# A change to a kernel

A Trainium2 kernel in raw Bass. Each change is traced through the code before it is run; then its result is given, and at the end why.

## The inputs

From the reference program:

~~~python
kernel_name = 'mk_dlrm_tower_d1_rec_r8_0800b3'
~~~

The reference program's inputs, by name, type and shape:

~~~text
r_dense_t: float32 [512, 256]
ids: int32 [512, 26]
tbl_0: float32 [1250, 64]
tbl_1: float32 [12500, 64]
tbl_2: float32 [12500, 64]
tbl_3: float32 [1250, 64]
tbl_4: float32 [1000, 64]
tbl_5: float32 [1000, 64]
tbl_6: float32 [12500, 64]
tbl_7: float32 [1250, 64]
tbl_8: float32 [1250, 64]
tbl_9: float32 [1250, 64]
tbl_10: float32 [1000, 64]
tbl_11: float32 [12500, 64]
tbl_12: float32 [1000, 64]
tbl_13: float32 [1000, 64]
tbl_14: float32 [1000, 64]
tbl_15: float32 [125000, 64]
tbl_16: float32 [1250, 64]
tbl_17: float32 [125000, 64]
tbl_18: float32 [1250, 64]
tbl_19: float32 [125000, 64]
tbl_20: float32 [12500, 64]
tbl_21: float32 [12500, 64]
tbl_22: float32 [1000, 64]
tbl_23: float32 [1000, 64]
tbl_24: float32 [12500, 64]
tbl_25: float32 [1000, 64]
W_top1: float32 [768, 512]
b_top1: float32 [512]
W_top2: float32 [512, 256]
b_top2: float32 [256]
W_top3: float32 [256, 1]
L0_rec_Wd: float32 [128, 256]
L0_rec_gd: float32 [128]
L0_rec_bd: float32 [128]
L0_rec_Ws: float32 [128, 64]
L0_rec_gs: float32 [128]
L0_rec_bs: float32 [128]
L0_rec_Wsi: float32 [32, 26]
L0_rec_gsi: float32 [32]
L0_rec_bsi: float32 [32]
L0_rec_Wl: float32 [512, 528]
L0_rec_gl: float32 [512]
L0_rec_bl: float32 [512]
~~~

## The kernel

This version passes the check below. Parts that the changes do not touch are left out, as marked.

~~~python
import numpy as np
import concourse.bass as bass
from concourse import mybir
from contextlib import ExitStack
BATCH = 512
N_SP = 26
D_SP = 64
E = 128
PROJ = 32
D_DENSE = 256
MAXD = 512
DIMS = 384
H1, H2 = 512, 256
EPS = 1e-5
P = 128
TILES = BATCH // P
HALF = P // 2
GROUPS = HALF * N_SP // P
CHUNKS = 4
# ... lines 20 to 22 left out
LAST_OF = [((EX * (m + 1)) * N_SP - 1) // P for m in range(CHUNKS)]
PAIRS = [list(range(0 if m == 0 else LAST_OF[m - 1] + 1, LAST_OF[m] + 1)) for m in range(CHUNKS)]
# ... lines 25 to 27 left out
PAIR_CHUNKS = PROJ // 2 * PROJ // P
EXTRA = 2 + 2 * PROJ
GRAM = 2 + PROJ
DUP = PROJ // 2
ZB = 2 + (GRAM + DUP) * PROJ
def feature_pairs():
    k = 1 + np.arange(PAIR_CHUNKS)[:, None, None] * 4 + np.arange(4)[None, :, None]
    first = np.broadcast_to(np.arange(PROJ)[None, None, :], (PAIR_CHUNKS, 4, PROJ))
    return first.reshape(PAIR_CHUNKS, P), ((first + k) % PROJ).reshape(PAIR_CHUNKS, P), \
        np.broadcast_to(k, first.shape).reshape(PAIR_CHUNKS, P)
def example_order():
    order = np.zeros(P, np.int64)
    for b in range(P):
# ... lines 41 to 47 stand in the diff
    ctx = ExitStack()
    with ctx:
        def sb(name, shape, dt=F32):
            return ctx.enter_context(nc.sbuf_tensor(name, shape, dt))
        def bank(name, cols=512):
            return ctx.enter_context(nc.psum_tensor(name, [P, cols], F32))
        def sem(name):
            return ctx.enter_context(nc.semaphore(name))
        ids_sb = sb("ids_sb", [P, TILES + 1, 2 * GROUPS], I32)
        idx = sb("idx", [P, TILES, 2 * GROUPS], I32)
        rows = sb("rows", [P, GROUPS, 2, D_SP])
        A = sb("setup_a_sb", [P, setup_a.shape[1]])
        B = sb("setup_b_sb", [P, setup_b.shape[1]])
        a_at, b_at = [0], [0]
        def part(of, at, n):
# ... lines 63 to 77 left out
        gl = part(B, b_at, 3)
        bl = part(B, b_at, 3)
        b1 = part(B, b_at, HT)
        b2 = part(B, b_at, H2 // P)
        w3 = part(B, b_at, H2 // P)
        gb = part(B, b_at, 4 * PAIR_CHUNKS).rearrange("p (w c) -> p w c", w=4)
        gb_x = part(B, b_at, 2)[0:PROJ, :]
        hot = part(B, b_at, 3 * PAIR_CHUNKS * EXTRA).rearrange("p (w c n) -> p w c n", w=3, c=PAIR_CHUNKS)
        hot_x = part(B, b_at, 2 * EXTRA)[0:PROJ, :].rearrange("p (w n) -> p w n", w=2)
        ones = sb("ones", [P, P])
        quad = sb("quad", [P, P])
        wsc = sb("wsc", [P, P])
        ws_g = sb("ws_g", [P, E])
        proj = sb("proj", [P, GROUPS, SPAN, PROJ])
        shift_l = sb("shift_l", [9, E], BF16)
# ... lines 93 to 98 stand in the diff
        wx = sb("wx", [PROJ, MAXD])
        wf = sb("wf", [EXTRA, MAXD])
# ... lines 101 to 107 stand in the diff
        wd = sb("wd", [P, 2, E])
        xt = sb("xt", [P, BATCH])
# ... lines 110 to 115 stand in the diff
        q_std = sb("q_std", [P, 4, 2])
        q_inv = sb("q_inv", [P, 4, 2])
        mix = sb("mix", [P, COLS])
        sq = sb("sq", [P, 2 * COLS])
        y_var = sb("y_var", [P, 2 * EX])
        y_std = sb("y_std", [P, 2 * EX])
        y_inv = sb("y_inv", [P, 2 * EX])
        tok = sb("tok", [P, 2, 2 * EX, GRAM])
        grams = sb("grams", [P, GRAM, CHUNKS * SLOTS])
# ... lines 125 to 136 stand in the diff
        p_rt = bank("p_rt")
        p_q = bank("p_q")
        p_mix = bank("p_mix")
        p_y = bank("p_y", 1024)
        p_g = bank("p_g")
        p_a = bank("p_a")
# ... lines 143 to 167 stand in the diff
        def real(t, m=0):
            return not isinstance(t, int) or 0 <= t < TILES
        def n(t, m=0):
            return CHUNKS * t + m + 1
        def free_after(eng, sem, count):
            if not isinstance(count, int) or count > 0:
                eng.wait_ge(sem, count)
        def chunk_cols(g, m):
            lo = max(FIRST_EX[g], EX * m)
            hi = min((P * g + P - 1) // N_SP, EX * m + EX - 1) + 1
            return (lo - EX * m) * PROJ, (hi - EX * m) * PROJ, lo - FIRST_EX[g], hi - FIRST_EX[g]
        @block.sync
        def _(sp):
            sp.dma_start(ids_sb[:, :, :], ids).then_inc(ids_in, 16)
# ... lines 182 to 192 stand in the diff
        @block.gpsimd
        def _(pool):
            pool.wait_ge(ids_in, 16)
            pool.tensor_tensor(idx[:, :, :], ids_sb[:, 0:TILES, :],
                               ids_sb[:, TILES:TILES + 1, :].broadcast_to([P, TILES, 2 * GROUPS]), ALU.add)\
                .then_inc(idx_made, 1)
            pool.wait_ge(idx_made, 1)
            for t in range(TILES):
                for m in range(CHUNKS):
                    if t:
                        pool.wait_ge(mix_done, n(t - 1, min(m + 1, CHUNKS - 1)))
                    for g in PAIRS[m]:
                        for half in range(2):
                            c = half * GROUPS + g
                            pool.indirect_dma_start(
                                out=rows[:, g, half, :], out_offset=None, in_=table,
                                in_offset=bass.IndirectOffsetOnAxis(ap=idx[:, t, c:c + 1], axis=0))\
                                .then_inc(gathered[m], 16)
        @block.tensor
        def _(pe):
            pe.wait_ge(ones_made, 1)
            pe.wait_ge(a_in, 16)
            pe.matmul(p_rt[:, 0:P], centre, ws2, start=True, stop=True)
            pe.matmul(p_rt[:, P:2 * P], ws2, centre, start=True, stop=True).then_inc(ws_centred, 1)
            pe.wait_ge(wsi_ready, 1)
            pe.matmul(p_q[0:9, 0:PROJ], ones[0:N_SP, 0:9], wsi_c[:, :], start=True, stop=True).then_inc(col_sums, 1)
            pe.wait_ge(wsc_ready, 1)
            pe.matmul(p_mix[:, 0:P], wsc[:, :], wsc[:, :], start=True, stop=True).then_inc(ws_ws, 1)
            pe.wait_ge(wd_ready, 1)
            pe.wait_ge(dn_in, 32)
            for k in range(2):
                mm = pe.matmul(p_a[:, :], wd[:, k, :], dn[:, k, :], start=(k == 0), stop=(k == 1))
# ... lines 225 to 250 stand in the diff
                    mm = pe.transpose(p_rt[:, i * P:(i + 1) * P],
                                      rows[:, g, :, :].rearrange("p h d -> p (h d)"), ident)
                mm.then_inc(rt_done, 1)
            def quad_rows(t, m):
                pe.wait_ge(rt_out, n(t, m))
                for i in range(len(PAIRS[m])):
                    mm = pe.matmul(p_q[:, i * P:(i + 1) * P], rows_t[:, i, :], quad[:, :], start=True, stop=True)
                mm.then_inc(q_done, 1)
            def mix_tables(t, m):
                pe.wait_ge(rows_scaled, n(t, m))
                for i, g in enumerate(NEEDS[m]):
                    lo, hi, j0, j1 = chunk_cols(g, m)
                    mm = pe.matmul(p_mix[:, lo:hi], rows[:, g, :, :].rearrange("p h d -> p (h d)"),
                                   proj[:, g, j0:j1, :], start=(i == 0), stop=(i == len(NEEDS[m]) - 1),
                                   skip_group_check=True)
                mm.then_inc(mix_done, 1)
# ... lines 267 to 274 left out
            def token_products(t, m):
# ... lines 276 to 278 left out
                for b in range(2 * EX):
                    j, s = b % 4, (EX // 4) * (b // EX) + b % EX // 4
                    mm = pe.matmul(p_g[32 * j:32 * j + 32, s * GRAM:(s + 1) * GRAM], tok[:, m % 2, b, 2:GRAM],
                                   tok[:, m % 2, b, :], start=True, stop=True)
                mm.then_inc(gram_done, 1)
            def turn_features(t):
                pe.wait_ge(zb_made, t + 1)
                free_after(pe, out_put, t)
                pe.transpose(p_b[0:EXTRA, 0:P], zb[:, 0:EXTRA], ident)
                for c in range(PAIR_CHUNKS):
                    mm = pe.transpose(p_a[:, c * P:(c + 1) * P], zp[:, c * P:(c + 1) * P], ident)
                mm.then_inc(zt_done, 1)
            def interact(t):
                pe.wait_ge(zt_out, t + 1)
                for o in range(4):
                    for c in range(PAIR_CHUNKS):
                        pe.matmul(p_a[:, o * P:(o + 1) * P], wp[:, c, o * P:(o + 1) * P], zt[:, c, :],
                                  start=(c == 0), stop=False)
                    mm = pe.matmul(p_a[:, o * P:(o + 1) * P], wf[:, o * P:(o + 1) * P],
                                   zt[0:EXTRA, PAIR_CHUNKS, :], start=False, stop=True)
                mm.then_inc(zc_done, 1)
            def feature_variance(t):
# ... lines 301 to 312 stand in the diff
                for o in range(H2 // P):
                    for k in range(HT):
                        mm = pe.matmul(p_b[:, o * P:(o + 1) * P], w2[:, k, o * P:(o + 1) * P], h1[:, k, :],
                                       start=(k == 0), stop=(k == HT - 1))
                mm.then_inc(h2_done, 1)
            def top3(t):
                pe.wait_ge(h2_out, t + 1)
                for k in range(H2 // P):
# ... lines 321 to 369 stand in the diff
            act.activation(q_std[:, 0, 0:1], eps, ACT.Sqrt)
            act.wait_ge(x_proj, 1)
            act.activation(x_sq[:, :], p_a[:, :], ACT.Square, scale=float(E) ** -0.5).then_inc(x_squared, 1)
            act.wait_ge(x_var, 1)
            act.activation(x_std[:, :], p_b[:, :], ACT.Sqrt, bias=eps).then_inc(x_rooted, 1)
            def rows_out(t, m):
                act.wait_ge(rt_done, n(t, m))
                w = len(PAIRS[m]) * P
                act.activation(rows_t[:, 0:len(PAIRS[m]), :], p_rt[:, 0:w], ACT.Copy).then_inc(rt_out, 1)
            def mix_move(t, m):
                act.wait_ge(mix_done, n(t, m))
                act.activation(mix[:, :], p_mix[:, :], ACT.Copy).then_inc(mix_out, 1)
            def row_root(t, m):
                act.wait_ge(q_red, n(t, m))
                k = len(PAIRS[m])
                act.activation(q_std[:, 0:k, :], q_var[:, 0:k, :], ACT.Sqrt, bias=eps).then_inc(q_rooted, 1)
            def gram_move(t, m):
# ... lines 387 to 389 left out
                act.activation(grams[:, :, m * SLOTS:(m + 1) * SLOTS].rearrange("p c s -> p s c"),
                               p_g[:, 0:SLOTS * GRAM].rearrange("p (s c) -> p s c", c=GRAM),
                               ACT.Copy).then_inc(gram_out, 1)
            def put_dense_token(t, m):
                if isinstance(t, int):
                    act.wait_ge(x_ready, t + 1)
                src = xt[:, bass.ds(t * P, P)].rearrange("p (j s) -> p s j", j=4)[:, m * SLOTS:(m + 1) * SLOTS, :]
                act.activation(tok[:, m % 2, :, 0].rearrange("p (s j) -> p s j", j=4), src, ACT.Copy)\
                    .then_inc(x_put, 1)
            def square(t, m):
                for half in range(2):
                    act.wait_ge(y_done, 2 * n(t, m) - 1 + half)
                    act.activation(sq[:, half * COLS:(half + 1) * COLS], p_y[:, half * COLS:(half + 1) * COLS],
                                   ACT.Square, scale=float(PROJ) ** -0.5).then_inc(y_squared, 1)
# ... lines 404 to 425 stand in the diff
                    i = act.activation(h2[:, o, :], p_b[:, o * P:(o + 1) * P], ACT.Relu, bias=b2[:, o:o + 1])
                i.then_inc(h2_out, 1)
            def outputs(t):
                act.wait_ge(out_done, t + 1)
# ... lines 430 to 471 stand in the diff
            def done(i):
                steps[0] += 1
                i.then_inc(dve_step, 1)
                dve.wait_ge(dve_step, steps[0])
            dve.memset(ones[:, :], 1.0).then_inc(ones_made, 1)
            dve.memset(tok[:, :, :, 1], 1.0)
            done(dve.memset(zb[:, 1:2], 1.0))
            dve.wait_ge(a_in, 16)
            mean_t, mean_r = small[0:N_SP, 0:1], small[:, 8:8 + GROUPS]
            done(dve.tensor_reduce(mean_t, wsi_t, AX.X, ALU.add))
            done(dve.tensor_scalar(mean_t, mean_t, 1.0 / PROJ, None, ALU.mult))
            dve.tensor_scalar(wsi_c[:, :], wsi_t, mean_t, None, ALU.subtract).then_inc(wsi_ready, 1)
            dve.wait_ge(ws_centred, 1)
            dve.tensor_copy(wsc[:, :], p_rt[:, 0:P]).then_inc(wsc_ready, 1)
            dve.tensor_tensor(ws_g[:, :], p_rt[:, P:2 * P], gs_row, ALU.mult)
            dve.wait_ge(dn_in, 32)
# ... lines 488 to 490 left out
            dve.tensor_tensor(wd[:, :, :], wd[:, :, :], mean_d.unsqueeze(2).broadcast_to([P, 2, E]),
                              ALU.subtract).then_inc(wd_ready, 1)
# ... lines 493 to 496 left out
            def make_proj(g0, g1):
                wide = [P, g1 - g0, SPAN, PROJ]
                dve.tensor_tensor(proj[:, g0:g1, :, :], wsi_rows[:, g0:g1, :].unsqueeze(2).broadcast_to(wide),
                                  own[:, g0:g1, :].unsqueeze(3).broadcast_to(wide), ALU.mult).then_inc(proj_ready, 1)
            make_proj(0, LAST_OF[0] + 1)
            dve.wait_ge(col_sums, 1)
            dve.tensor_copy(split[:, 0, 0:E], bs_row)
            done(dve.tensor_copy(split[:, 0, E:E + PROJ], p_q[0:9, 0:PROJ]))
            dve.wait_ge(ws_ws, 1)
            dve.tensor_tensor(quad[:, :], p_mix[:, 0:P], same_half, ALU.mult).then_inc(quad_ready, 1)
# ... lines 507 to 509 left out
            done(dve.tensor_tensor(split_h[:, 2, :], split[:, 1, :], split_h[:, 1, :], ALU.subtract))
            for lo, hi, at in ((0, E, 0), (E, E + PROJ, 3)):
                here = split[:, 0, lo:hi]
                done(dve.tensor_scalar(here, split_h[:, 0, lo:hi], pick[:, at:at + 1], None, ALU.mult))
                for k in (1, 2):
                    done(dve.scalar_tensor_tensor(out=here, in0=split_h[:, k, lo:hi],
                                                  scalar=pick[:, at + k:at + k + 1], in1=here,
                                                  op0=ALU.mult, op1=ALU.add))
            dve.tensor_copy(shift_l[:, :], split[:, 0, 0:E])
            dve.tensor_copy(shift_r[:, :, :], split[:, 0, E:E + PROJ].unsqueeze(1).broadcast_to([9, EX, PROJ]))\
                .then_inc(shift_ready, 1)
            def dense_token(t):
                at = slice(t * P, (t + 1) * P)
                dve.wait_ge(x_rooted, 1)
# ... lines 524 to 530 stand in the diff
                dve.tensor_tensor(ca, gb[:, 1, :], gb[:, 2, :], ALU.mult)
                dve.tensor_tensor(cc, gb[:, 2, :], gb[:, 3, :], ALU.mult)
                done(dve.tensor_tensor(aa, gb[:, 0, :], gb[:, 1, :], ALU.mult))
                wide = [P, PAIR_CHUNKS, EXTRA]
                done(dve.tensor_tensor(m_sel[:, :, :], hot[:, 0, :, :], ac.unsqueeze(2).broadcast_to(wide), ALU.mult))
                for w, s in ((1, ca), (2, cc)):
                    done(dve.tensor_tensor(m_tmp[:, :, :], hot[:, w, :, :], s.unsqueeze(2).broadcast_to(wide), ALU.mult))
                    done(dve.tensor_tensor(m_sel[:, :, :], m_sel[:, :, :], m_tmp[:, :, :], ALU.add))
                done(dve.tensor_scalar(m_x[:, :], hot_x[:, 0, :], gb_x[:, 0:1], None, ALU.mult))
# ... lines 540 to 565 stand in the diff
                dve.wait_ge(q_done, n(t, m))
                dve.tensor_tensor(prod[:, 0:k, :, :], p_q[:, 0:k * P].rearrange("p (g h d) -> p g h d", h=2, d=D_SP),
                                  here, ALU.mult).then_inc(prod_done, 1)
                dve.wait_ge(prod_done, n(t, m))
                dve.tensor_reduce(q_var[:, 0:k, :], prod[:, 0:k, :, :], AX.X, ALU.add).then_inc(q_red, 1)
# ... lines 571 to 573 left out
                dve.tensor_tensor(here, here, q_inv[:, 0:k, :].unsqueeze(3).broadcast_to([P, k, 2, D_SP]),
                                  ALU.mult).then_inc(rows_scaled, 1)
            def token_variance(t, m):
                for half in range(2):
                    dve.wait_ge(y_squared, 2 * n(t, m) - 1 + half)
                    dve.tensor_reduce(y_var[:, half * EX:(half + 1) * EX],
                                      sq[:, half * COLS:(half + 1) * COLS].rearrange("p (b q) -> p b q", q=PROJ),
                                      AX.X, ALU.add).then_inc(y_red, 1)
# ... lines 582 to 592 left out
            def features(t):
                dve.wait_ge(gram_out, n(t, CHUNKS - 1))
                free_after(dve, zt_done, t)
                dve.transpose(zb[:, 2:2 + GRAM * PROJ], grams[:, :, :].rearrange("p c s -> p (c s)"))\
                    .then_inc(z_turned, 1)
                dve.wait_ge(z_turned, 2 * t + 1)
                dve.tensor_copy(zb[:, 0:1], x_sum[:, bass.ds(t, 1)])
                at = 2 + GRAM * PROJ
                dve.tensor_copy(zb[:, at:at + DUP * PROJ], zb[:, 2 + 2 * PROJ:2 + (2 + DUP) * PROJ])\
                    .then_inc(z_turned, 1)
                dve.wait_ge(z_turned, 2 * t + 2)
                base = zb[:, EXTRA + PROJ:EXTRA + PROJ + 1]
                diagonals = bass.AP(base.tensor, base.offset, [base.ap[0], [PROJ, PROJ // 2], [PROJ + 1, PROJ]])
                dve.tensor_copy(zp[:, :].rearrange("p (k q) -> p k q", q=PROJ), diagonals).then_inc(zb_made, 1)
            def sum_squares(t):
# ... lines 608 to 630 stand in the diff
                    token_variance(*before)
            dve.wait_ge(b_in, 16)
            dense_token(0)
            step(0, 0)
# ... lines 635 to 656 stand in the diff
    x = {k: np.asarray(v) for k, v in inputs.items()}
    tables = [x[f"tbl_{k}"] for k in range(N_SP)]
    table = np.concatenate(tables, axis=0)
    starts = np.cumsum([0] + [t.shape[0] for t in tables[:-1]]).astype(np.int32)
    def cols(*parts):
        out = []
        for p in parts:
            p = np.asarray(p, np.float32).reshape(p.shape[0], -1)
            out.append(np.concatenate([p, np.zeros((P - p.shape[0], p.shape[1]), np.float32)]))
        return np.ascontiguousarray(np.concatenate(out, axis=1))
    def halves(v, k):
        return v.reshape(k, P).T
    flat = np.arange(GROUPS * P).reshape(GROUPS, P)
    of_table, of_example = flat % N_SP, flat // N_SP
    offsets = np.tile(starts[of_table].T, (1, 2))
    ids = x["ids"].reshape(TILES, 2 * GROUPS, P).transpose(2, 0, 1)
    ids = np.ascontiguousarray(np.concatenate([ids, offsets[:, None, :]], axis=1)).astype(np.int32)
# ... lines 674 to 680 left out
    setup_a = cols(eye, eye - np.float32(1 / P), (half_of[:, None] == half_of) / np.float32(E),
# ... lines 682 to 684 left out
    first, second, k = feature_pairs()
# ... lines 686 to 688 left out
    w_pairs = wl_t[i * (i - 1) // 2 + j]
    w_pairs[twice] = 0
    w_pairs = np.ascontiguousarray(w_pairs.transpose(1, 0, 2))
    tok = np.arange(PROJ) + 1
    w_dense_token = np.ascontiguousarray(wl_t[tok * (tok - 1) // 2])
    gsi, bsi = x["L0_rec_gsi"], x["L0_rec_bsi"]
    gb = np.stack([gsi[first], gsi[second], bsi[first], bsi[second]]).transpose(2, 0, 1)
    hot = np.zeros((P, 3, PAIR_CHUNKS, EXTRA), np.float32)
    for c in range(PAIR_CHUNKS):
        hot[np.arange(P), 0, c, 2 + PROJ + first[c]] = 1
        hot[np.arange(P), 1, c, 2 + PROJ + second[c]] = 1
        hot[:, 2, c, 1] = E
    hot_x = np.zeros((PROJ, 2, EXTRA), np.float32)
    hot_x[np.arange(PROJ), 0, 2 + np.arange(PROJ)] = 1
    hot_x[:, 1, 0] = 1
    setup_b = cols(x["L0_rec_gd"][:, None], x["L0_rec_bd"][:, None], halves(x["L0_rec_gl"][:DIMS], 3),
# ... lines 705 to 717 stand in the diff
            for k, v in arrays.items()]
    out = nc.dram_tensor("out_y", (1, BATCH), mybir.dt.float32, kind="ExternalOutput").ap()
    dlrm_tower(nc, *args, out)
    r = run_bass_kernel_spmd(nc, [arrays], core_ids=[0])
    y = r.results[0]["out_y"].reshape(TILES, P)
    got = np.zeros((TILES, P), np.float32)
    got[:, order] = y
    return got.reshape(BATCH, 1)
~~~

## The check

Each version is built for the chip and then run in the instruction-level simulator with its race detector on. The run must end, and the outputs must be finite and agree with the reference within bounds. A version can fail by a data race, a semaphore race, a deadlock, NaN or inf, wrong values, a read of memory that it has not written, or a refusal by the build. The simulator fills memory that was never written with NaN and refuses most reads of bytes that still belong to an earlier tile. The race detector takes semaphore waits and drains, with what follows from them, as order. Queue order serves between TensorE's matmuls and transposes, except in the row-tile case below; on another engine it does not order a compute instruction's write after an earlier compute instruction's read, whatever the distance. It also counts as data races, when nothing orders them, two engines on one PSUM bank and 32-partition quadrant, reads included; two matmuls from different row tiles of one tiling mode into one bank and quadrant; and two Pool instructions in which different Q7 cores both read or both write the same 16 partitions, the cores being counted from each operand's start partition. A wait on an engine's compute instruction covers its earlier compute instructions. Most reads of SBUF or PSUM bytes last written under another tensor's name are refused, padding included.

## Change 1, to the kernel above

~~~diff
--- before.py
+++ after.py
@@ -41,7 +41,7 @@
         half, m, i = b // HALF, b % HALF // EX, b % EX
         order[32 * (i % 4) + SLOTS * m + (EX // 4) * half + i // 4] = b
     return order
-def dlrm_tower(nc, table, ids, setup_a, setup_b, w_pairs, w_dense_token, w_top1, w_top2, dense, w_dense, out):
+def dlrm_tower(nc, table, ids, setup_a, setup_b, w_pairs, w_dense_token, w_top1, w_top1_dense, w_top2, dense, w_dense, out):
     F32, BF16, I32 = mybir.dt.float32, mybir.dt.bfloat16, mybir.dt.int32
     ALU, ACT, AX = mybir.AluOpType, mybir.ActivationFunctionType, mybir.AxisListType
     HT = H1 // P
@@ -93,6 +93,9 @@
         shift_r = sb("shift_r", [9, EX, PROJ], BF16)
         wsi_c = sb("wsi_c", [N_SP, PROJ])
         small = sb("small", [P, 64])
+        ac, ca, cc, aa = (small[:, 32 + 4 * k:36 + 4 * k] for k in range(4))
+        row_sum, less_mean = small[:, 48:52], small[:, 52:56]
+        row_sum_x, less_mean_x = small[0:EXTRA, 56:57], small[0:EXTRA, 57:58]
         split = sb("split", [9, 2, E + PROJ])
         split_h = sb("split_h", [9, 3, E + PROJ], BF16)
         wp = sb("wp", [P, PAIR_CHUNKS, MAXD])
@@ -101,7 +104,8 @@
         m_sel = sb("m_sel", [P, PAIR_CHUNKS, EXTRA])
         m_tmp = sb("m_tmp", [P, PAIR_CHUNKS, EXTRA])
         m_x = sb("m_x", [PROJ, EXTRA])
-        w1 = sb("w1", [P, 5, H1])
+        w1 = sb("w1", [P, 3, H1])
+        w1_d = sb("w1_d", [P, 2, H1])
         w2 = sb("w2", [P, HT, H2])
         bias1 = sb("bias1", [P, HT])
         dn = sb("dn", [P, 2, BATCH])
@@ -110,6 +114,7 @@
         x_sq = sb("x_sq", [P, BATCH])
         x_std = sb("x_std", [P, BATCH])
         x_sum = sb("x_sum", [P, TILES])
+        h1_dense = sb("h1_dense", [P, HT, BATCH])
         rows_t = sb("rows_t", [P, 4, P])
         prod = sb("prod", [P, 4, 2, D_SP])
         q_var = sb("q_var", [P, 4, 2])
@@ -125,12 +130,12 @@
         zb = sb("zb", [P, ZB])
         zp = sb("zp", [P, PAIR_CHUNKS * P])
         zt = sb("zt", [P, PAIR_CHUNKS + 1, P])
+        zc = sb("zc", [P, 4, P])
         z_sq = sb("z_sq", [P, 4, P])
         z_sum = sb("z_sum", [P, P])
         z_std = sb("z_std", [P, P])
         z_inv = sb("z_inv", [P, P])
-        zn = sb("zn", [P, 3, P])
-        dn_t = sb("dn_t", [P, 2, P])
+        h1_pre = sb("h1_pre", [P, HT, P])
         h1 = sb("h1", [P, HT, P])
         h2 = sb("h2", [P, H2 // P, P])
         y_sb = sb("y_sb", [1, BATCH])
@@ -143,25 +148,29 @@
         p_b = bank("p_b")
         def sems(*names):
             return [ctx.enter_context(nc.semaphore(name)) for name in names]
-        ids_in, a_in, b_in, wp_in, w1_in, w2_in, dn_in = sems(
-            "ids_in", "a_in", "b_in", "wp_in", "w1_in", "w2_in", "dn_in")
+        ids_in, a_in, b_in, wp_in, w1_in, w1_d_in, w2_in, dn_in = sems(
+            "ids_in", "a_in", "b_in", "wp_in", "w1_in", "w1_d_in", "w2_in", "dn_in")
         ones_made, tok_ones_made, dve_step, idx_made = sems("ones_made", "tok_ones_made", "dve_step", "idx_made")
-        ws_centred, col_sums, ws_ws, x_proj, x_var, x_squared, x_rooted, extra_done, sums_done = sems(
-            "ws_centred", "col_sums", "ws_ws", "x_proj", "x_var", "x_squared", "x_rooted", "extra_done", "sums_done")
-        wsi_ready, wsc_ready, quad_ready, wd_ready, proj_ready, shift_ready, select_ready, x_ready, wf_ready, \
-            top_ready = sems("wsi_ready", "wsc_ready", "quad_ready", "wd_ready", "proj_ready", "shift_ready",
-                             "select_ready", "x_ready", "wf_ready", "top_ready")
+        ws_centred, col_sums, ws_ws, x_proj, x_var, x_squared, x_rooted, extra_done, sums_done, bias_done = sems(
+            "ws_centred", "col_sums", "ws_ws", "x_proj", "x_var", "x_squared", "x_rooted", "extra_done", "sums_done",
+            "bias_done")
+        wsi_ready, wsc_ready, quad_ready, wd_ready, proj_ready, shift_ready, select_ready, x_ready = sems(
+            "wsi_ready", "wsc_ready", "quad_ready", "wd_ready", "proj_ready", "shift_ready", "select_ready", "x_ready")
+        dense_done, dense_out, pair_means, extra_mean, pairs_ready, wf_ready, bias_ready, top_ready = sems(
+            "dense_done", "dense_out", "pair_means", "extra_mean", "pairs_ready", "wf_ready", "bias_ready", "top_ready")
+        sums_out, = sems("sums_out")
         gathered = sems(*[f"gathered{m}" for m in range(CHUNKS)])
         rt_done, rt_out, q_done, prod_done, q_red, q_rooted, q_inverted, rows_scaled, mix_done, mix_out = sems(
             "rt_done", "rt_out", "q_done", "prod_done", "q_red", "q_rooted", "q_inverted", "rows_scaled",
             "mix_done", "mix_out")
         y_done, y_squared, y_red, y_rooted, y_inverted, tok_made, x_put, gram_done, gram_out = sems(
             "y_done", "y_squared", "y_red", "y_rooted", "y_inverted", "tok_made", "x_put", "gram_done", "gram_out")
-        z_turned, zb_made, zt_done, zt_out, zc_done, z_squared, z_summed, zvar_done, z_rooted, z_inverted = sems(
-            "z_turned", "zb_made", "zt_done", "zt_out", "zc_done", "z_squared", "z_summed", "zvar_done",
-            "z_rooted", "z_inverted")
-        z_normed, dn_put, h1_done, h1_out, h2_done, h2_out, out_done, out_put, stored = sems(
-            "z_normed", "dn_put", "h1_done", "h1_out", "h2_done", "h2_out", "out_done", "out_put", "stored")
+        z_turned, zb_made, zt_done, zt_out, zc_done, zc_out, z_squared, z_summed, zvar_done, z_rooted = sems(
+            "z_turned", "zb_made", "zt_done", "zt_out", "zc_done", "zc_out", "z_squared", "z_summed", "zvar_done",
+            "z_rooted")
+        z_inverted, h1_done, h1_scaled, h1_summed, h1_out, h2_done, h2_out, out_done, out_put, stored = sems(
+            "z_inverted", "h1_done", "h1_scaled", "h1_summed", "h1_out", "h2_done", "h2_out", "out_done", "out_put",
+            "stored")
         block = ctx.enter_context(nc.Block())
         def back(t, m, k):
             return (t, m - k) if k <= m else (t - 1, m - k + CHUNKS)
@@ -182,11 +191,15 @@
             sp.dma_start(A[:, :], setup_a).then_inc(a_in, 16)
             sp.dma_start(wd[:, :, :], w_dense).then_inc(dn_in, 16)
             sp.dma_start(dn[:, :, :], dense).then_inc(dn_in, 16)
+            sp.dma_start(w1_d[:, :, :], w_top1_dense).then_inc(w1_d_in, 16)
             sp.dma_start(B[:, :], setup_b).then_inc(b_in, 16)
             sp.dma_start(wp[:, :, :], w_pairs).then_inc(wp_in, 16)
             sp.dma_start(wx[:, :], w_dense_token).then_inc(wp_in, 16)
-            sp.dma_start(w1[:, :, :], w_top1).then_inc(w1_in, 16)
-            sp.dma_start(w2[:, :, :], w_top2).then_inc(w2_in, 16)
+            sp.wait_ge(gathered[0], 32 * len(PAIRS[0]))
+            for k in range(3):
+                sp.dma_start(w1[:, k, :], w_top1[:, k, :]).then_inc(w1_in, 16)
+            for k in range(HT // 2):
+                sp.dma_start(w2[:, 2 * k:2 * k + 2, :], w_top2[:, 2 * k:2 * k + 2, :]).then_inc(w2_in, 16)
             sp.wait_ge(out_put, TILES)
             sp.dma_start(out, y_sb[:, :]).then_inc(stored, 16)
             sp.wait_ge(stored, 16)
@@ -225,26 +238,34 @@
             mm.then_inc(x_proj, 1)
             pe.wait_ge(x_squared, 1)
             pe.matmul(p_b[:, :], ones[:, :], x_sq[:, :], start=True, stop=True).then_inc(x_var, 1)
-            pe.wait_ge(quad_ready, 1)
-            pe.wait_ge(proj_ready, 1)
-            def extra_weights():
+            def dense_share(h):
+                at = {0: p_y[:, 0:BATCH], 1: p_y[:, BATCH:2 * BATCH], 2: p_g[:, :], 3: p_b[:, :]}[h]
+                pe.wait_ge(w1_d_in, 16)
+                if h == 3:
+                    pe.wait_ge(x_rooted, 1)
+                for k in range(2):
+                    mm = pe.matmul(at, w1_d[:, k, h * P:(h + 1) * P], dn[:, k, :], start=(k == 0), stop=(k == 1))
+                mm.then_inc(dense_done, 1)
+            def extra_weights(chunks):
                 pe.wait_ge(select_ready, 1)
-                pe.wait_ge(x_rooted, 1)
-                for c in range(PAIR_CHUNKS):
+                pe.wait_ge(dense_out, HT)
+                for c in chunks:
                     pe.matmul(p_b[0:EXTRA, :], m_sel[:, c, :], wp[:, c, :], start=(c == 0), stop=False)
-                pe.matmul(p_b[0:EXTRA, :], m_x[:, :], wx[:, :], start=False, stop=True).then_inc(extra_done, 1)
-            def bias_and_sums():
+                if PAIR_CHUNKS - 1 in chunks:
+                    pe.matmul(p_b[0:EXTRA, :], m_x[:, :], wx[:, :], start=False, stop=True).then_inc(extra_done, 1)
+            def token_sums():
+                pe.wait_ge(x_ready, TILES)
+                for t in range(TILES):
+                    mm = pe.matmul(p_a[:, t:t + 1], xt[:, t * P:(t + 1) * P], ones[:, 0:1], start=True, stop=True)
+                mm.then_inc(sums_done, 1)
+            def top_bias():
                 pe.wait_ge(wf_ready, 1)
-                pe.wait_ge(w1_in, 16)
+                pe.wait_ge(w1_in, 48)
                 for h in range(HT):
                     for k in range(3):
-                        pe.matmul(p_b[:, h:h + 1], w1[:, k, h * P:(h + 1) * P], bl[:, k:k + 1],
-                                  start=(k == 0), stop=(k == 2))
-                pe.wait_ge(x_ready, TILES)
-                for t in range(TILES):
-                    mm = pe.matmul(p_b[:, HT + t:HT + t + 1], xt[:, t * P:(t + 1) * P], ones[:, 0:1],
-                                   start=True, stop=True)
-                mm.then_inc(sums_done, 1)
+                        mm = pe.matmul(p_b[:, h:h + 1], w1[:, k, h * P:(h + 1) * P], bl[:, k:k + 1],
+                                       start=(k == 0), stop=(k == 2))
+                mm.then_inc(bias_done, 1)
             def transpose_rows(t, m):
                 pe.wait_ge(gathered[m], 32 * len(PAIRS[m]) * (t + 1))
                 for i, g in enumerate(PAIRS[m]):
@@ -301,12 +322,11 @@
                 pe.wait_ge(z_summed, t + 1)
                 pe.matmul(p_b[:, 0:P], ones[:, :], z_sum[:, :], start=True, stop=True).then_inc(zvar_done, 1)
             def top1(t):
-                pe.wait_ge(z_normed, t + 1)
-                pe.wait_ge(dn_put, t + 1)
+                pe.wait_ge(zc_out, t + 1)
                 for h in range(HT):
-                    for k in range(5):
-                        mm = pe.matmul(p_a[:, h * P:(h + 1) * P], w1[:, k, h * P:(h + 1) * P],
-                                       dn_t[:, k - 3, :] if k >= 3 else zn[:, k, :], start=(k == 0), stop=(k == 4))
+                    for k in range(3):
+                        mm = pe.matmul(p_a[:, h * P:(h + 1) * P], w1[:, k, h * P:(h + 1) * P], zc[:, k, :],
+                                       start=(k == 0), stop=(k == 2))
                 mm.then_inc(h1_done, 1)
             def top2(t):
                 pe.wait_ge(h1_out, t + 1)
@@ -321,49 +341,62 @@
                     mm = pe.matmul(p_a[0:1, 0:P], w3[:, k:k + 1], h2[:, k, :], start=(k == 0), stop=(k == 1))
                 mm.then_inc(out_done, 1)
             def step(t, m):
+                before, third = back(t, m, 1), back(t, m, 3)
+                if real(t):
+                    transpose_rows(t, m)
+                if m == 0 and isinstance(t, int) and t == 0:
+                    dense_share(1)
+                if m == 1 and real(t - 2):
+                    feature_variance(t - 2)
+                if real(*before):
+                    mix_tables(*before)
+                if m == 0 and real(t - 2):
+                    interact(t - 2)
+                if m == 2 and real(t - 2):
+                    top2(t - 2)
+                if real(t):
+                    quad_rows(t, m)
                 if m == 3 and real(t - 1):
                     turn_features(t - 1)
-                if m == 0 and real(t - 2):
-                    feature_variance(t - 2)
-                if real(t):
-                    transpose_rows(t, m)
-                if m == 1 and real(t - 2):
-                    top2(t - 2)
-                before, third = back(t, m, 1), back(t, m, 3)
-                if real(*before):
-                    mix_tables(*before)
-                if m == 3 and real(t - 1):
-                    interact(t - 1)
-                if real(t):
-                    quad_rows(t, m)
-                if m == 1 and real(t - 2):
-                    top3(t - 2)
                 if real(*third):
                     token_products(*third)
-                if m == 0 and real(t - 2):
+                if m == 1 and real(t - 2):
                     top1(t - 2)
+                if m == 2 and real(t - 2):
+                    top3(t - 2)
                 if real(*before):
                     widen(*before)
-            for t in range(2):
-                for m in range(CHUNKS):
-                    if (t, m) == (0, 1):
-                        pe.wait_ge(proj_ready, 2)
-                        pe.wait_ge(shift_ready, 1)
-                    step(t, m)
-                    if (t, m) == (0, 2):
-                        extra_weights()
-                    if (t, m) == (0, 3):
-                        bias_and_sums()
-                    if (t, m) == (1, 2):
-                        pe.wait_ge(top_ready, 1)
-                        pe.wait_ge(w2_in, 16)
+            dense_share(0)
+            pe.wait_ge(quad_ready, 1)
+            pe.wait_ge(proj_ready, 1)
+            step(0, 0)
+            dense_share(2)
+            dense_share(3)
+            pe.wait_ge(dense_out, 2)
+            pe.wait_ge(shift_ready, 1)
+            step(0, 1)
+            pe.wait_ge(proj_ready, 2)
+            step(0, 2)
+            extra_weights([0, 1])
+            step(0, 3)
+            extra_weights([2, 3])
+            step(1, 0)
+            token_sums()
+            step(1, 1)
+            top_bias()
+            step(1, 2)
+            pe.wait_ge(sums_out, 1)
+            pe.wait_ge(bias_ready, 1)
+            step(1, 3)
+            pe.wait_ge(pairs_ready, PAIR_CHUNKS)
+            pe.wait_ge(top_ready, 1)
+            pe.wait_ge(w2_in, 32)
             with pe.Fori(2, TILES) as t:
                 for m in range(CHUNKS):
                     step(t, m)
-            for m in range(CHUNKS):
-                step(TILES, m)
-            for m in range(2):
-                step(TILES + 1, m)
+            for t in range(TILES, TILES + 2):
+                for m in range(3 if t > TILES else CHUNKS):
+                    step(t, m)
         @block.scalar
         def _(act):
             act.wait_ge(a_in, 16)
@@ -404,22 +437,40 @@
             def token_root(t, m):
                 act.wait_ge(y_red, 2 * n(t, m))
                 act.activation(y_std[:, :], y_var[:, :], ACT.Sqrt, bias=eps).then_inc(y_rooted, 1)
+            def dense_move(h):
+                act.wait_ge(dense_done, h + 1)
+                at = {0: p_y[:, 0:BATCH], 1: p_y[:, BATCH:2 * BATCH], 2: p_g[:, :], 3: p_b[:, :]}[h]
+                act.activation(h1_dense[:, h, :], at, ACT.Copy).then_inc(dense_out, 1)
+            def centre_extra():
+                act.wait_ge(extra_mean, 1)
+                act.activation(wf[:, :], p_b[0:EXTRA, :], ACT.Identity, bias=less_mean_x).then_inc(wf_ready, 1)
+            def scale_pairs(c):
+                act.wait_ge(pair_means, 1)
+                act.wait_ge(extra_done, 1)
+                act.activation(wp[:, c, :], wp[:, c, :], ACT.Identity, bias=less_mean[:, c:c + 1],
+                               scale=aa[:, c:c + 1]).then_inc(pairs_ready, 1)
+            def finish_top():
+                act.wait_ge(bias_ready, 1)
+                for h in range(HT):
+                    act.activation(h1_dense[:, h, :], h1_dense[:, h, :], ACT.Identity, bias=bias1[:, h:h + 1])
+                for k in range(3):
+                    i = act.activation(w1[:, k, :], w1[:, k, :], ACT.Copy, scale=gl[:, k:k + 1])
+                i.then_inc(top_ready, 1)
             def features_out(t):
                 act.wait_ge(zt_done, t + 1)
                 act.activation(zt[:, 0:PAIR_CHUNKS, :], p_a[:, :], ACT.Copy)
                 act.activation(zt[0:EXTRA, PAIR_CHUNKS, :], p_b[0:EXTRA, 0:P], ACT.Copy).then_inc(zt_out, 1)
-            def feature_squares(t):
+            def interactions_out(t):
                 act.wait_ge(zc_done, t + 1)
-                act.activation(z_sq[:, :, :], p_a[:, :], ACT.Square, scale=float(MAXD) ** -0.5).then_inc(z_squared, 1)
+                act.activation(zc[:, :, :], p_a[:, :], ACT.Copy).then_inc(zc_out, 1)
+                act.wait_ge(zc_out, t + 1)
+                act.activation(z_sq[:, :, :], zc[:, :, :], ACT.Square, scale=float(MAXD) ** -0.5).then_inc(z_squared, 1)
             def feature_root(t):
                 act.wait_ge(zvar_done, t + 1)
                 act.activation(z_std[:, :], p_b[:, 0:P], ACT.Sqrt, bias=eps).then_inc(z_rooted, 1)
-                act.activation(dn_t[:, :, :], dn[:, :, bass.ds(t * P, P)], ACT.Copy).then_inc(dn_put, 1)
             def relu1(t):
-                act.wait_ge(h1_done, t + 1)
-                for h in range(HT):
-                    i = act.activation(h1[:, h, :], p_a[:, h * P:(h + 1) * P], ACT.Relu, bias=bias1[:, h:h + 1])
-                i.then_inc(h1_out, 1)
+                act.wait_ge(h1_summed, t + 1)
+                act.activation(h1[:, :, :], h1_pre[:, :, :], ACT.Relu).then_inc(h1_out, 1)
             def relu2(t):
                 act.wait_ge(h2_done, t + 1)
                 for o in range(H2 // P):
@@ -430,42 +481,53 @@
                 act.activation(y_sb[:, bass.ds(t * P, P)], p_a[0:1, 0:P], ACT.Copy).then_inc(out_put, 1)
             def step(t, m):
                 before, second, third = (back(t, m, k) for k in (1, 2, 3))
+                if real(t):
+                    rows_out(t, m)
+                if m == 1 and real(t - 2):
+                    feature_root(t - 2)
+                if real(*second):
+                    token_root(*second)
+                if real(*before):
+                    mix_move(*before)
+                if m == 0 and real(t - 2):
+                    interactions_out(t - 2)
+                if m == 2 and real(t - 2):
+                    relu2(t - 2)
                 if m == 3 and real(t - 1):
                     features_out(t - 1)
-                if m == 0 and real(t - 2):
-                    feature_root(t - 2)
-                if real(t):
-                    rows_out(t, m)
-                if real(*second):
-                    token_root(*second)
-                if m == 1 and real(t - 2):
-                    relu2(t - 2)
-                if real(*before):
-                    mix_move(*before)
-                if m == 3 and real(t - 1):
-                    feature_squares(t - 1)
                 if real(t):
                     row_root(t, m)
                 if real(*third):
                     gram_move(*third)
-                if m == 0 and real(t - 2):
-                    relu1(t - 2)
-                if m == 1 and real(t - 2):
+                if m == 2 and real(t - 2):
                     outputs(t - 2)
                 if real(*before):
                     put_dense_token(*before)
                     square(*before)
-            for t in range(2):
-                for m in range(CHUNKS):
-                    step(t, m)
-            act.wait_ge(top_ready, 1)
+                if m == 1 and real(t - 2):
+                    relu1(t - 2)
+            dense_move(0)
+            step(0, 0)
+            for h in range(1, HT):
+                dense_move(h)
+            for m in range(1, CHUNKS):
+                step(0, m)
+            step(1, 0)
+            centre_extra()
+            scale_pairs(0)
+            scale_pairs(1)
+            step(1, 1)
+            scale_pairs(2)
+            scale_pairs(3)
+            step(1, 2)
+            step(1, 3)
+            finish_top()
             with act.Fori(2, TILES) as t:
                 for m in range(CHUNKS):
                     step(t, m)
-            for m in range(CHUNKS):
-                step(TILES, m)
-            for m in range(2):
-                step(TILES + 1, m)
+            for t in range(TILES, TILES + 2):
+                for m in range(3 if t > TILES else CHUNKS):
+                    step(t, m)
         @block.vector
         def _(dve):
             steps = [0]
@@ -524,7 +586,6 @@
                 done(dve.reciprocal(xt[:, at], x_std[:, at]))
                 done(dve.tensor_tensor(xt[:, at], xt[:, at], p_a[:, at], ALU.mult))
                 dve.tensor_scalar(xt[:, at], xt[:, at], gd, bd, ALU.mult, ALU.add).then_inc(x_ready, 1)
-            ac, ca, cc, aa = (small[:, 32 + 4 * k:36 + 4 * k] for k in range(4))
             def selectors():
                 dve.wait_ge(b_in, 16)
                 dve.tensor_tensor(ac, gb[:, 0, :], gb[:, 3, :], ALU.mult)
@@ -540,26 +601,17 @@
                 dve.wait_ge(wp_in, 32)
                 dve.scalar_tensor_tensor(out=m_x[:, :], in0=hot_x[:, 1, :], scalar=gb_x[:, 1:2], in1=m_x[:, :],
                                          op0=ALU.mult, op1=ALU.add).then_inc(select_ready, 1)
-            def pair_weights():
-                rs, ms = small[:, 0:PAIR_CHUNKS], small[:, 4:4 + PAIR_CHUNKS]
+            def pair_sums(chunks):
+                for c in chunks:
+                    i = dve.tensor_reduce(row_sum[:, c:c + 1], wp[:, c, :], AX.X, ALU.add)
+                if PAIR_CHUNKS - 1 in chunks:
+                    done(i)
+                    dve.scalar_tensor_tensor(out=less_mean, in0=row_sum, scalar=-1.0 / MAXD, in1=aa, op0=ALU.mult,
+                                             op1=ALU.mult).then_inc(pair_means, 1)
+            def extra_sums():
                 dve.wait_ge(extra_done, 1)
-                for c in range(PAIR_CHUNKS):
-                    i = dve.tensor_reduce(rs[:, c:c + 1], wp[:, c, :], AX.X, ALU.add)
-                done(i)
-                done(dve.scalar_tensor_tensor(out=ms, in0=rs, scalar=1.0 / MAXD, in1=aa, op0=ALU.mult, op1=ALU.mult))
-                for c in range(PAIR_CHUNKS):
-                    dve.tensor_scalar(wp[:, c, :], wp[:, c, :], aa[:, c:c + 1], ms[:, c:c + 1], ALU.mult, ALU.subtract)
-                rx = small[0:EXTRA, 60:61]
-                done(dve.tensor_reduce(rx, p_b[0:EXTRA, :], AX.X, ALU.add))
-                done(dve.tensor_scalar(rx, rx, 1.0 / MAXD, None, ALU.mult))
-                dve.tensor_scalar(wf[:, :], p_b[0:EXTRA, :], rx, None, ALU.subtract).then_inc(wf_ready, 1)
-            def top_weights():
-                dve.wait_ge(sums_done, 1)
-                dve.tensor_tensor(bias1[:, :], p_b[:, 0:HT], b1, ALU.add)
-                dve.tensor_copy(x_sum[:, :], p_b[:, HT:HT + TILES])
-                for k in range(3):
-                    i = dve.tensor_scalar(w1[:, k, :], w1[:, k, :], gl[:, k:k + 1], None, ALU.mult)
-                i.then_inc(top_ready, 1)
+                done(dve.tensor_reduce(row_sum_x, p_b[0:EXTRA, :], AX.X, ALU.add))
+                dve.tensor_scalar(less_mean_x, row_sum_x, -1.0 / MAXD, None, ALU.mult).then_inc(extra_mean, 1)
             def scale_rows(t, m):
                 k, g0 = len(PAIRS[m]), PAIRS[m][0]
                 here = rows[:, g0:g0 + k, :, :]
@@ -608,23 +660,30 @@
                 dve.wait_ge(z_squared, t + 1)
                 dve.tensor_reduce(z_sum[:, :], z_sq[:, :, :].rearrange("p o b -> p b o"), AX.X, ALU.add)\
                     .then_inc(z_summed, 1)
-            def normalise(t):
+            def invert_deviation(t):
                 dve.wait_ge(z_rooted, t + 1)
                 dve.reciprocal(z_inv[:, :], z_std[:, :]).then_inc(z_inverted, 1)
+            def first_layer(t):
                 dve.wait_ge(z_inverted, t + 1)
-                free_after(dve, h1_done, t)
-                dve.tensor_tensor(zn[:, :, :], p_a[:, 0:DIMS].rearrange("p (k b) -> p k b", k=3),
-                                  z_inv[:, :].unsqueeze(1).broadcast_to([P, 3, P]), ALU.mult).then_inc(z_normed, 1)
+                dve.wait_ge(h1_done, t + 1)
+                free_after(dve, h1_out, t)
+                dve.tensor_tensor(h1_pre[:, :, :], p_a[:, :].rearrange("p (h b) -> p h b", h=HT),
+                                  z_inv[:, :].unsqueeze(1).broadcast_to([P, HT, P]), ALU.mult).then_inc(h1_scaled, 1)
+                dve.wait_ge(h1_scaled, t + 1)
+                dve.tensor_tensor(h1_pre[:, :, :], h1_pre[:, :, :], h1_dense[:, :, bass.ds(t * P, P)], ALU.add)\
+                    .then_inc(h1_summed, 1)
             def step(t, m):
                 before, second = (back(t, m, k) for k in (1, 2))
                 if real(*second):
                     make_tokens(*second)
-                if m == 0 and real(t - 2):
-                    normalise(t - 2)
-                if m == 3 and real(t - 1):
-                    sum_squares(t - 1)
+                if m == 1 and real(t - 2):
+                    invert_deviation(t - 2)
                 if real(t):
                     scale_rows(t, m)
+                if m == 0 and real(t - 2):
+                    sum_squares(t - 2)
+                if m == 1 and real(t - 2):
+                    first_layer(t - 2)
                 if m == 2 and real(t - 1):
                     features(t - 1)
                 if real(*before):
@@ -635,22 +694,29 @@
             make_proj(LAST_OF[0] + 1, GROUPS)
             step(0, 1)
             selectors()
+            step(0, 2)
             dense_token(1)
-            step(0, 2)
+            pair_sums([0, 1])
+            step(0, 3)
             dense_token(2)
             dense_token(3)
-            step(0, 3)
-            pair_weights()
+            pair_sums([2, 3])
             step(1, 0)
-            top_weights()
-            for m in range(1, CHUNKS):
-                step(1, m)
+            extra_sums()
+            step(1, 1)
+            dve.wait_ge(sums_done, 1)
+            dve.tensor_copy(x_sum[:, :], p_a[:, 0:TILES]).then_inc(sums_out, 1)
+            step(1, 2)
+            dve.wait_ge(bias_done, 1)
+            dve.tensor_tensor(bias1[:, :], p_b[:, 0:HT], b1, ALU.add).then_inc(bias_ready, 1)
+            step(1, 3)
+            dve.wait_ge(top_ready, 1)
             with dve.Fori(2, TILES) as t:
                 for m in range(CHUNKS):
                     step(t, m)
-            for m in range(CHUNKS):
-                step(TILES, m)
-            step(TILES + 1, 0)
+            for t in range(TILES, TILES + 2):
+                for m in range(2 if t > TILES else CHUNKS):
+                    step(t, m)
 def kernel(**inputs):
     import concourse.bacc as bacc
     from concourse.bass_utils import run_bass_kernel_spmd
@@ -705,13 +771,13 @@
                    halves(x["L0_rec_bl"][:DIMS], 3), halves(x["b_top1"], H1 // P), halves(x["b_top2"], H2 // P),
                    halves(x["W_top3"][:, 0], H2 // P), gb, np.stack([gsi, bsi], axis=1), hot, hot_x)
     w1 = x["W_top1"]
-    w1 = np.concatenate([w1[:DIMS], w1[MAXD:]]).reshape(5, P, H1).transpose(1, 0, 2)
+    w1, w1_dense = (w.reshape(-1, P, H1).transpose(1, 0, 2) for w in (w1[:DIMS], w1[MAXD:]))
     w2 = x["W_top2"].reshape(H1 // P, P, H2).transpose(1, 0, 2)
     order = example_order()
     dense = x["r_dense_t"].reshape(TILES, P, D_DENSE)[:, order].reshape(BATCH, 2, P).transpose(2, 1, 0)
     w_dense = x["L0_rec_Wd"].reshape(E, 2, P).transpose(2, 1, 0)
     arrays = {"table": table, "ids": ids, "setup_a": setup_a, "setup_b": setup_b, "w_pairs": w_pairs,
-              "w_dense_token": w_dense_token, "w_top1": w1, "w_top2": w2, "dense": dense, "w_dense": w_dense}
+              "w_dense_token": w_dense_token, "w_top1": w1, "w_top1_dense": w1_dense, "w_top2": w2, "dense": dense, "w_dense": w_dense}
     arrays = {f"in_{k}": np.ascontiguousarray(v) for k, v in arrays.items()}
     nc = bacc.Bacc("TRN2", target_bir_lowering=False, num_devices=1)
     args = [nc.dram_tensor(k, v.shape, mybir.dt.from_np(v.dtype), kind="ExternalInput").ap()
~~~

### Trace

**Step 1, the hunks.**
- Signature, host code: `w_top1` shrinks to 3 blocks, and `w_top1_dense` (2 blocks) follows it.
- SBUF: `ac..aa`, `row_sum`, `less_mean` and the `_x` pair are columns 32 to 57 of `small`. New are `w1_d`, `h1_dense`, `zc`, `h1_pre`; gone are `zn`, `dn_t`.
- Semaphores: new `w1_d_in`, `dense_done/out`, `pair_means`, `extra_mean`, `pairs_ready`, `bias_done/ready`, `sums_out`, `zc_out`, `h1_scaled/summed`.
- Sync: `w1` in 3 DMAs, `w2` in 2, behind `gathered[0]`.
- Tensor: `dense_share` into p_y, p_g, p_b; split `extra_weights`; `token_sums` in p_a; `top_bias` in p_b; tail work moved between chunks.
- Scalar: `dense_move`, `centre_extra`, `scale_pairs`, `finish_top`, `interactions_out`, `relu1` from `h1_pre`.
- Vector: `pair_sums`, `extra_sums`, `first_layer`, new prologue order, `wait_ge(top_ready, 1)`.

**Step 2, names, shapes, loads.** The `arrays` order is table, ids, setup_a, setup_b, w_pairs, w_dense_token, w_top1, w_top1_dense, w_top2, dense, w_dense, which matches the signature. `w1[:DIMS]` gives 3 blocks of 128 rows, `w1[MAXD:]` gives 2. Three `w1` DMAs make 48 and two `w2` DMAs make 32, and the waits ask for exactly these full totals. The Sync wait `32 * len(PAIRS[0])` is tile 0's whole gather count on `gathered[0]`; tile 1's gathers into that semaphore wait for `mix_done`, which follows PE's own wait on the first total. Net SBUF growth is under 10 KiB per partition (`h1_dense` is 8 KiB), and the bank list still totals eight. The column ranges of `small` printed here do not overlap; lines 488 to 490 are left out.

**Step 3, dense shares.** Does p_y meet its first `widen` too early? Shares 0 and 1 fill its two banks, and `pe.wait_ge(dense_out, 2)` stands before `step(0, 1)`, the first `widen`. Share 3 overwrites p_b only after `x_rooted`, by which Scalar has read the variance. p_g is first reused in `step(0, 3)`; `extra_weights([0, 1])` has waited for `dense_out` 4 before that. Can this cycle? Scalar does move 0, then `step(0, 0)`, then moves 1 to 3. PE's `quad_rows(0,0)` needs `rt_out`, which comes from Scalar's `step(0, 0)`, behind move 0 alone; share 0 is issued before it. No cycle arises.

**Step 4, projection readiness.** `mix_tables(0,0)` in `step(0, 1)` uses groups up to `LAST_OF[0]`, covered by the first `make_proj` and `proj_ready` 1. `mix_tables(0,1)` comes in `step(0, 2)`, after the wait for 2. `shift_ready` still precedes the first `widen`.

**Step 5, pair weights.** Vector reads `wp` in `pair_sums` after `selectors` waited for `wp_in` 32. The last reduction is closed by `done(i)`, so `row_sum` is complete before `less_mean`. Scalar rewrites `wp` after `pair_means` (Vector has read) and `extra_done` (PE has read). PE's first `interact` is in `step(2, 0)`, past `pairs_ready` 4. The p_b accumulation stays open over `step(0, 3)`; no matmul of that step targets p_b, so its bits survive.

**Step 6, p_b and p_a in the prologue.** `extra_sums` reads p_b, then `extra_mean` lets Scalar read it: two readers of one bank, ordered. `top_bias` writes p_b after `wf_ready`, which follows both. Each of its column groups ends before the next `start=True`; by the Trainium skill's PSUM page that clears bits, not the finished data. Vector reads it under `bias_done`. `token_sums` enters p_a after all four `x_ready`, so all of Vector's dense-token reads are over. PE waits for `sums_out` and `bias_ready` before `step(1, 3)`, where `turn_features(0)` reuses both banks.

Is `x_sum` fresh in `features(0)`, which is in Vector's `step(1, 2)`, just after the copy? Queue order is insufficient, but `dve.wait_ge(z_turned, 1)` waits on a later Vector instruction, and so covers the earlier copy.

**Step 7, in-place Scalar work.** `finish_top` rereads `h1_dense`, written by the same engine: is that ordered? `wf_ready` is a later Scalar increment, PE waits on it before `bias_done`, Vector answers with `bias_ready`, and Scalar waits there. The chain covers all four moves. The same chain places the `w1` rewrite after PE's unscaled reads and after the load, and brings `b_in` for `gl`. Scaling `w1` after the bias product keeps `bl` unscaled, as the algebra wants. Vector waits for `top_ready` before any `first_layer`; PE does before any `top1`.

**Step 8, prologue waits for a cycle.** Vector's `sums_done` after `step(1, 1)` needs PE's `token_sums` after `step(1, 0)`. PE's `top_bias` needs `wf_ready` from Scalar after its `step(1, 0)`, itself needing `extra_sums` after Vector's `step(1, 0)`. Vector's `bias_done` needs only PE after `step(1, 1)`. `features(0)` needs `gram_out` 4, from Scalar's `step(1, 2)`, which comes after `scale_pairs`; those need `pair_means` and `extra_done` from earlier. PE holds at `bias_ready` until Vector's `step(1, 2)` is done, and that needs nothing from PE's `step(1, 3)`. Every edge points back.

**Step 9, one loop trip, t=2, tile 0.** m=0: `interact(0)` writes p_a after `zt_out`; Scalar copies it to `zc`, waits on `zc_out`, squares; Vector sums. m=1: `feature_variance` writes p_b, whose features were read before `zt_out`; `feature_root`, `invert_deviation`; `top1` writes p_a after `zc_out` 1; `first_layer` reads p_a under `h1_done` 1; `relu1` ends the Scalar step. Vector's early wait for `z_rooted` needs PE's `feature_variance` and Scalar's `feature_root`, both ahead of anything that needs this step's `scale_rows`. m=2: `top2` writes p_b after `h1_out`, by which Scalar has read the variance; `top3` writes p_a after `h2_out`, which follows Vector's p_a read through `h1_scaled`, `h1_summed`, `h1_out`. m=3: `turn_features(1)` waits for `out_put` 1, and `top3` saw `h2_out`, so both banks are clear.

**Step 10, reuse by the next tile.** `zc`: the next write waits for `zc_done` 2, after PE's earlier `top1`; Scalar's own Square read is covered through `z_squared`, `z_summed` and PE's later matmul. `z_sq` and `z_sum` close over the same chain. `z_inv`: the next `reciprocal` follows Vector's own wait on `h1_scaled`. `h1_pre`: `free_after(dve, h1_out, t)`. `h1`: `h1_summed` implies `h1_done`, past the former `top2`. `zt`: `zt_done` follows the former `interact`.

**Step 11, operands and tail.** `first_layer` has one PSUM input, and its add uses SBUF alone. The Scalar page allows `[128,1]` pointer scale and bias. The last trips are PE and Scalar at (5,0..2), Vector at (5,0..1); tile 3's output is at (5,2), so `out_put` reaches 4.

**Step 12, weighing.** No fault was found. The riskiest new access is the in-place bias add on `h1_dense`, closed by `act.wait_ge(bias_ready, 1)` through `wf_ready`; next is p_a shared by four tail stages, closed by `free_after(pe, out_put, t)` and `h2_out`. What remains uncertain is the left-out lines, such as the gram waits. The forecast is a pass.

Verdict before the run: it passes the check (chance of passing: 87 in 100).

### Result

The version passed the check.

## Why change 1 passed

A near version failed with a data race:

~~~text
PsumBankConflict: PSUM bank conflict (core 0): PE WRITE(p_b) and the earlier DVE READ(p_b) both use PSUM bank 7, partitions 0-31, and nothing orders them: the earlier instruction is DVE instruction #122 and engine PE is only synchronized with DVE instructions through #119.
Prior Instruction I-1939 : DVE TensorTensor wait:S[bias_done]>=1 out=[dt.float32@bias1_set:[[4, 128], [1, 4]]] in=[dt.float32@p_b_set:[[512, 128], [1, 4]], dt.float32@setup_b_sb_set+8:[[958, 128], [1, 4]]] op=AluOpType.add  update:S[bias_ready]++1
[cut]
~~~

From that version to this one:

~~~diff
--- before.py
+++ after.py
@@ -387,4 +387,5 @@
             step(1, 2)
             pe.wait_ge(sums_out, 1)
+            pe.wait_ge(bias_ready, 1)
             step(1, 3)
             pe.wait_ge(pairs_ready, PAIR_CHUNKS)
~~~

The easiest place to break is p_b between the top-layer bias and tile 0's feature transpose. `top_bias` writes `p_b[:, h:h + 1]`. Vector reads `p_b[:, 0:HT]` into `bias1` only after its `step(1, 2)`. PE's `step(1, 3)` then runs `turn_features(0)`, which transposes into `p_b[0:EXTRA, 0:P]`.

The transpose's own wait, `pe.wait_ge(zb_made, t + 1)`, is met by `features(0)`. That sits inside Vector's `step(1, 2)`, ahead of the bias add, so it orders nothing about that read. `free_after(pe, out_put, t)` is empty at t = 0, and `sums_out` comes earlier still. Only `pe.wait_ge(bias_ready, 1)` before `step(1, 3)` covers the read, since the add itself increments `bias_ready`.

The near version lacks that line. Its message names the add, Vector #122, reading p_b, with PE synchronized only through #119. The PE write is not named beyond p_b; it is likely this transpose.

The rule comes from the check's text and the message: two engines on one bank and quadrant must be ordered, reads included. The Trainium skill's PSUM page reports the same collision as a hardware error.

In the kernel before the change, `pe.wait_ge(top_ready, 1)` after `step(1, 2)` gave this protection, because `top_ready` followed Vector's p_b reads.

The trace in hindsight. The forecast was right. Step 6 decided it: PE waits for `sums_out` and `bias_ready` before `step(1, 3)`, where `turn_features(0)` reuses both banks. The near run shows the second of those waits is needed. Step 12 named the `h1_dense` bias add and then p_a as riskiest, not this p_b read, though step 6 had closed it.

The growth in step 2 recounts to 9.5 KiB per partition, the prologue waits in step 8 point back, and `out_put` reaches 4 in step 11.

Step 4 took the groups of chunk 0 without the left-out `NEEDS` lines, and the gram waits rest on left-out lines. The pass settles both doubts for the simulator only.

To carry over. When setup work that borrows a PSUM bank is moved later among pipeline steps, check that the bank's next writer on another engine waits, directly or through a chain, on a semaphore raised by the borrowed bank's last reader or by a later compute instruction or drain of that engine, not by an earlier one.
